# A change to a kernel

A Trainium2 kernel in raw Bass. Each change is traced through the code before it is run; then its result is given, and at the end why.

## The inputs

From the reference program:

~~~python
kernel_name = 'mk_conv_preact_d4_conv_nhwc256_a6b0e0'
~~~

The reference program's inputs, by name, type and shape:

~~~text
x: float32 [1, 64, 64, 256]
L0_conv_W1: float32 [256, 256, 1, 1]
L0_conv_W3: float32 [256, 256, 3, 3]
L0_conv_W5: float32 [256, 256, 5, 5]
L0_conv_Wdw: float32 [768, 1, 3, 3]
L0_conv_Wproj: float32 [256, 256, 1, 1]
L0_conv_temperature: float32 [8, 1, 1]
L1_conv_w1: float32 [3, 3, 256, 256]
L1_conv_b1: float32 [256]
L1_conv_w2: float32 [3, 3, 256, 256]
L1_conv_b2: float32 [256]
L2_conv_offset_w: float32 [3, 3, 256, 27]
L2_conv_offset_b: float32 [1, 1, 1, 27]
L2_conv_dcn_weight: float32 [256, 256, 3, 3]
L3_conv_mask_h: float32 [8, 64, 64]
L3_conv_mask_w: float32 [8, 64, 64]
L3_conv_Wq: float32 [256, 256]
L3_conv_bq: float32 [256]
L3_conv_Wk: float32 [256, 256]
L3_conv_bk: float32 [256]
L3_conv_Wv: float32 [256, 256]
L3_conv_bv: float32 [256]
L3_conv_Wlepe: float32 [5, 5, 1, 256]
L3_conv_blepe: float32 [256]
L3_conv_Wo: float32 [256, 256]
L3_conv_bo: float32 [256]
~~~

## The kernel

This version passes the check below. Parts that the changes do not touch are left out, as marked.

~~~python
import numpy as np
import concourse.bass as bass
from concourse import mybir
from contextlib import ExitStack
F32, F32R, F16 = mybir.dt.float32, mybir.dt.float32r, mybir.dt.float16
I32 = mybir.dt.int32
ALU = mybir.AluOpType
ACT = mybir.ActivationFunctionType
AX = mybir.AxisListType
ds = bass.ds
P = 128
SIDE = 64
PX = SIDE * SIDE
C = 256
CB = C // P
GROUP = 8
CH = 512
ROWS = CH // SIDE
NCH = PX // CH
HEADS, HD = 8, 32
HPB = P // HD
PAD5 = SIDE + 4
PAD3 = SIDE + 2
class Names:
    def __init__(self, nc, stack, stage):
        self.nc, self.stack, self.stage = nc, stack, stage
    def sb(self, name, shape, dt=F32):
        return self.stack.enter_context(self.nc.sbuf_tensor(f"{self.stage}_{name}", shape, dt))
    def ps(self, name, shape, dt=F32):
        return self.stack.enter_context(self.nc.psum_tensor(f"{self.stage}_{name}", shape, dt))
    def sem(self, name):
        return self.stack.enter_context(self.nc.semaphore(f"{self.stage}_{name}"))
# ... lines 33 to 45 left out
        self.shift = n.sb("gn_shift", [P, CB])
# ... lines 47 to 104 left out
TILE_ROWS = 4
# ... lines 106 to 114 left out
HALVES = (((0, 0), 0), ((1, 0), 0), ((1, 0), 1), ((0, 0), 1), ((1, 1), 0), ((0, 1), 0), ((1, 1), 1), ((0, 1), 1),
# ... lines 116 to 120 left out
ON_TENSOR = len(HALVES) - 1
# ... lines 122 to 124 left out
LATE = {"out": 0.9, "sums": 2.2, "invert": 0.8, "low": 2.2, "turn": 0.8, "image": 8.0, "raw": (4.5, 7.5), "pe": 22.0}
# ... lines 126 to 131 left out
    for u, (blk, pair) in enumerate(units):
# ... lines 133 to 195 left out
        start, _, engine, step = min((max(clock[engine], ready(step, *q[0])), place, engine, step)
                                     for engine, steps in queues.items()
                                     for place, (step, q) in enumerate(steps.items()) if q)
        at = queues[engine][step].pop(0)
# ... lines 200 to 202 left out
def conv_qkv(nc, x_dram, gm_dram, wq_dram, wk_dram, wv_dram, wdw_dram, heads_dram, pick_dram, ident_dram, q_dram,
             parts_dram, vt_dram):
    with ExitStack() as stack:
# ... lines 206 to 209 left out
        spare = n.sb("spare", [P, PX])
# ... lines 211 to 223 left out
        gm = n.sb("group_mean", [P, P])
        ident = n.sb("ident", [P, P])
# ... lines 226 to 231 left out
        gn = GroupNorm(n)
# ... lines 233 to 239 left out
        own = n.sem("dve_step")
# ... lines 241 to 250 left out
        summed = n.sem("summed")
# ... lines 252 to 276 left out
        with nc.Block() as block:
# ... lines 278 to 497 left out
            def _(dve):
# ... lines 499 to 587 left out
                def out(i):
# ... lines 589 to 597 left out
                    last = made_at.get((blk, h), [0] * TILE_ROWS)
                    if not pair:
                        dve.wait_ge(own, max(last))
                        for j, src, f in ((0, top, 4.5), (3, low, -4.5)):
                            ins = combine(y[j], src, f, y[j])
# ... lines 603 to 633 left out
                def tap(at, k):
# ... lines 635 to 637 left out
                    rows = SIDE // 2
                    y0, y1 = max(h * rows, -dy), min((h + 1) * rows, SIDE - dy)
                    x0, x1 = max(0, -dx), min(SIDE, SIDE - dx)
                    if kind == 0:
                        top = h * (SIDE - Q_ROWS)
                        src = padded(q_rows[:, :], SIDE)[:, y0 + dy - top:y1 + dy - top, x0 + dx:x1 + dx]
                    else:
                        src = padded(image(blk), SIDE)[:, y0 + dy:y1 + dy, x0 + dx:x1 + dx]
                    dst = padded(work[:, at % 2, :], SIDE)[:, y0 - h * rows:y1 - h * rows, x0:x1]
                    w = (wdws if kind else wdw)[:, kind * CB + ob, t:t + 1]
                    if t == 4:
# ... lines 649 to 657 left out
                        else:
                            dve.wait_ge(lowed, normed_halves.index(at - 2) + 1)
                            dve.wait_ge(highed, normed_halves.index(at - 2) + 1)
                        tapped[at % 2] = up(dve.tensor_scalar(dst, src, w, None, ALU.mult))
                    else:
                        dve.wait_ge(own, tapped[at % 2])
                        ins = dve.scalar_tensor_tensor(out=dst, in0=src, scalar=w, in1=dst, op0=ALU.mult, op1=ALU.add)
                        if t == 8:
                            ins.then_inc(deep, 1)
# ... lines 667 to 685 left out
                def diagonals():
                    dve.wait_ge(m_done, 2 * NU - 2)
                    for t in range(9):
                        ins = dve.tensor_scalar(diag[:, t, :], ident[:, :], wdws[:, HALVES[ON_TENSOR][0][0] * CB + CB - 1, t:t + 1],
                                                None, ALU.mult)
                    ins.then_inc(diagonals_made, 1)
                reads = 0
                for step, *at in order:
# ... lines 694 to 708 left out
                    elif step == "diagonals":
                        diagonals()
PARTS = 3
QC = 456
NB = PARTS * QC
NNB = 3
# ... lines 715 to 720 stand in the diff
        n = Names(nc, stack, "att")
        R = 8
        LAG = 5
        FOUR = 4
        FOURS = MT // FOUR
        TS = 4
        qs = n.sb("q_stack", [P, 2, PX], F16)
        ks = n.sb("k_stack", [P, 2, PX], F16)
        vs = [n.sb(f"v_stack{i}", [P, MT, HD]) for i in range(2)]
        e = n.sb("exp", [P, R, PARTS, QC])
# ... lines 731 to 734 left out
        affine = n.sb("affine", [P, NG, 2])
        scale, shift = affine[:, :, 0], affine[:, :, 1]
        cur = n.sb("affine_now", [P, 2, 2])
        spare = n.sb("spare", [P, 4])
        sc = n.ps("scores", [P, 2, PARTS, CH])
        pv = n.ps("pv", [P, 2, CH])
# ... lines 741 to 746 stand in the diff
        exped = n.sem("exped")
        summed = n.sem("pv_done")
        added = n.sem("exps_added")
        totaled = n.sem("exp_sums_done")
        pv_free = n.sem("pv_free")
        cur_ready = n.sem("affine_now_ready")
        stored = [n.sem(f"out_stored{i}") for i in range(2)]
        LOADS = 8
        STORES = PARTS + 1
        ADDS = FOUR - 1
        CLEARED = 7
        def adds_until(mt):
            return 1 + mt // FOUR * ADDS + max(mt % FOUR, 1)
        with nc.Block() as block:
# ... lines 761 to 772 stand in the diff
                    sp.wait_ge(pv_free, head * NNB + (nb + 3))
                    for c in range(PARTS):
                        sp.dma_start(o_dram[nb * PARTS + c, ds(head, 1), :, :].rearrange("h c n -> (h c) n"),
# ... lines 776 to 782 stand in the diff
                    for s in range(2):
                        for nb in range(NNB):
                            store(hp * 2 + s, nb, (s * NNB + nb) % 2)
                        load(hp * 2 + (2 + s), s)
# ... lines 787 to 796 stand in the diff
            @block.tensor
            def _(pe):
                def score_part(s, nb, mt, c):
                    for k in range(0, P, HD):
                        mm = pe.matmul(sc[k:k + HD, mt % 2, c, 0:QC],
                                       ks[:, s, mt * P + k:mt * P + k + HD],
                                       qs[:, s, BEGIN[nb] + c * QC:BEGIN[nb] + (c + 1) * QC], start=True, stop=True)
                    return mm
                def scores(s, nb, mt):
                    for c in range(PARTS):
                        mm = score_part(s, nb, mt, c)
                    mm.then_inc(scored, 1)
                def total(g, slot, i, c):
                    if c == 0:
# ... lines 811 to 826 stand in the diff
                        for c in range(PARTS):
                            mm = pe.matmul(pv[c * HD:(c + 1) * HD, slot, 0:QC], vs[s][:, mt, :],
                                           e[:, mt % R, c, :], start=mt == 0, stop=mt == MT - 1)
                        mm.then_inc(summed, 1)
                        if mt % FOUR < PARTS:
                            if mt < FOUR:
                                total(g - 1, 1 - slot, FOURS - 1, mt)
                            else:
# ... lines 835 to 847 stand in the diff
                            if nb == 0:
# ... lines 849 to 856 stand in the diff
            def _(act):
                rate = act.alloc_register("exp_scale")
                def exp(g, slot, mt):
                    act.activation(e[:, mt % R, :, :], sc[:, mt % 2, :, 0:QC], ACT.Exp, scale=rate,
                                   bias=cur[:, slot, 1:2]).then_inc(exped, 1)
                def body(g, slot):
                    act.reg_load(rate, scale[0:1, ds(g, 1)].bitcast(I32))
                    act.wait_ge(cur_ready, g + 1)
                    for mt in range(MT):
                        act.wait_ge(scored, g * MT + (mt + 1))
                        if not isinstance(g, int) or g * MT + mt >= R:
                            act.wait_ge(summed, g * MT + (mt + 1 - R))
# ... lines 869 to 884 stand in the diff
                dve.tensor_scalar(scale, temp[:, :], 1.0 / (UNIT_SCALE * UNIT_SCALE), None, ALU.mult).then_inc(tstep, 1)
                dve.tensor_scalar(shift, temp[:, :], -1.0, None, ALU.mult).then_inc(tstep, 1)
                dve.wait_ge(tstep, 2)
                dve.tensor_tensor(shift, shift, temp[:, :], ALU.max).then_inc(tstep, 1)
                dve.wait_ge(tstep, 3)
                dve.tensor_scalar(temp[:, :], shift, -1.0, SCORE_RANGE, ALU.mult, ALU.add).then_inc(tstep, 1)
                dve.wait_ge(tstep, 4)
                dve.tensor_scalar(shift, temp[:, :], 0.0, None, ALU.min).then_inc(tstep, 1)
# ... lines 893 to 895 left out
                dve.memset(pick[:, :, :].rearrange("p c d -> p (c d)")[:, 0:PARTS * HD:HD + 1], 1.0).then_inc(tstep, 1)
                dve.memset(four[:, TS - 1, :, :], 0.0).then_inc(added, 1)
                for i in range(2):
                    dve.memset(spare[:, i:i + 1], 0.0).then_inc(pv_free, 1)
                def put(g, slot):
                    dve.tensor_copy(cur[:, slot, :], affine[:, ds(g, 1), :].rearrange("p g a -> p (g a)")).then_inc(cur_ready, 1)
                def add(g, i):
# ... lines 903 to 905 left out
                    dve.wait_ge(exped, g * MT + (i * FOUR + 2))
                    if not isinstance(g, int) or g or i >= TS:
                        dve.wait_ge(totaled, g * (FOURS * PARTS) + (i - TS + 1) * PARTS + PARTS)
                    dve.tensor_tensor(t, e[:, at, :, :], e[:, at + 1, :, :], ALU.add).then_inc(added, 1)
                    for k in (2, 3):
                        dve.wait_ge(exped, g * MT + (i * FOUR + k + 1))
                        dve.wait_ge(added, done + (k - 1))
                        dve.tensor_tensor(t, t, e[:, at + k, :, :], ALU.add).then_inc(added, 1)
                def move(g, slot):
                    dve.wait_ge(totaled, g * (FOURS * PARTS) + (FOURS * PARTS + PARTS))
                    if not isinstance(g, int) or g >= 2:
                        dve.wait_ge(stored[slot], (g - slot) * (8 * STORES))
                    rows = slice(0, PARTS * HD + PARTS)
                    dve.tensor_copy(out[rows, slot, :], pv[rows, slot, 0:QC]).then_inc(pv_free, 1)
# ... lines 920 to 941 left out
SEG = M1 // C
NEWTON = 5
def project(nc, o_dram, sum_dram, w_dram, spread_dram, X, gn):
    with ExitStack() as stack:
# ... lines 946 to 964 left out
        added = n.sem("added")
# ... lines 966 to 975 left out
        with nc.Block() as block:
# ... lines 977 to 987 left out
            def _(dve):
                def add(c):
# ... lines 990 to 1045 left out
        self.sem, self.value = n.sem(name), 0
# ... lines 1047 to 1056 left out
        bias = n.sb("bias", [P, 2, CB])
# ... lines 1058 to 1060 left out
        rows = n.sb("row_sums", [1, 2, C])
# ... lines 1062 to 1068 left out
        ps_s = n.ps("ps_s", [P, 8])
        loaded = n.sem("loaded")
# ... lines 1071 to 1076 left out
        V = Count(n, "vector_done")
        A = Count(n, "scalar_done")
        at = {}
# ... lines 1080 to 1108 left out
                made("row", dve.tensor_copy(rows[0:1, 0, :], ps_r[0:1, :]))
# ... lines 1110 to 1225 left out
TAPS = 9
TAB = SIDE + 2
TILES = PX // P
OM = 3 * TAPS
OMW = 32
TOGETHER = P // OMW
# ... lines 1232 to 1244 left out
        mask = n.sb("mask", [P, TILES, TAPS])
# ... lines 1246 to 1250 left out
        ps_t = n.ps("ps_t", [P, 2, CH])
# ... lines 1252 to 1259 left out
        turned = n.sem("turned")
# ... lines 1261 to 1263 left out
        masked = n.sem("masked")
        V = Count(n, "vector_done")
        pair = table_dram[0:TAB * TAB, :].rearrange("(y x) (d c) -> d y x c", x=TAB, c=C)
# ... lines 1267 to 1398 left out
def deform(nc, ident, w, table_dram, X, IDX, CW, gn):
    with ExitStack() as stack:
# ... lines 1401 to 1403 left out
        GS = 15
        BATCH = 3
        VS = 6
        BANKS = 2
# ... lines 1408 to 1412 left out
        ps_v = n.ps("ps_v", [P, BANKS, 2, C])
        ps_t = n.ps("ps_t", [P, BANKS, 2, CB, P])
        ps_o = n.ps("ps_o", [P, 2, CB, CH])
        got = [n.sem(f"gathered{i}") for i in range(GS // BATCH)]
        first = n.sem("first_product")
        step = n.sem("step")
        turned = n.sem("turned")
        kept = n.sem("turned_moved")
        product = n.sem("product")
        added = n.sem("added")
# ... lines 1423 to 1444 left out
                def move(p):
                    gr, at = divmod(2 * p, GT * TAPS)
                    (gt, k), (gt2, k2) = divmod(at, TAPS), divmod(at + 1, TAPS)
                    if at == 0 and gr >= 2:
                        act.wait_ge(product, gr - 1)
                    act.wait_ge(turned, p + 1)
                    if gt == gt2:
                        act.activation(vt[:, gr % 2, k:k + 2, :, gt * P:(gt + 1) * P], ps_t[:, p % BANKS, :, :, :],
                                       ACT.Identity).then_inc(kept, 1)
                    else:
                        act.activation(vt[:, gr % 2, k, :, gt * P:(gt + 1) * P], ps_t[:, p % BANKS, 0, :, :], ACT.Identity)
                        act.activation(vt[:, gr % 2, k2, :, gt2 * P:(gt2 + 1) * P], ps_t[:, p % BANKS, 1, :, :],
                                       ACT.Identity).then_inc(kept, 1)
# ... lines 1458 to 1549 left out
UNIT = 16
UNITS = SIDE // UNIT
# ... lines 1552 to 1555 left out
SETS = CB * NCH // CHUNKS_AT_ONCE
# ... lines 1557 to 1564 left out
        self.V_, self.L = V_, L
        self.w = n.sb("w_local", [P, CB, LT])
        self.bias = n.sb("b_local", [P, CB, HPB])
        self.eye = n.sb("eye_folded", [P, HD])
# ... lines 1569 to 1572 left out
        self.summed = n.sem("local_summed")
# ... lines 1574 to 1623 left out
def qkv_linear(nc, gm, w_dram, b_dram, wl_dram, bl_dram, eye_dram, x3_dram, X, Q, K, V_, QT, gn, ahead):
    with ExitStack() as stack:
        n = Names(nc, stack, "lin")
        w = n.sb("w", [P, 3, CB, C])
        bias = n.sb("bias", [P, 3, CB])
# ... lines 1629 to 1632 left out
        loaded = n.sem("loaded")
        aside = n.sem("x_aside")
# ... lines 1635 to 1637 left out
        moved = n.sem("moved")
# ... lines 1639 to 1648 left out
        with nc.Block() as block:
# ... lines 1650 to 1664 left out
            def _(act):
                gn.scalar_std(act)
                act.wait_ge(gn.ready, 1)
                for c in range(NCH):
                    for b in range(CB):
                        act.activation(xn[:, b, c * CH:(c + 1) * CH], X[:, b, c * CH:(c + 1) * CH], ACT.Identity,
                                       scale=gn.scale[:, b:b + 1], bias=gn.shift[:, b:b + 1]).then_inc(normed, 1)
                act.wait_ge(loaded, 16 * 5)
                for i, (c, m, ob) in enumerate(work):
# ... lines 1674 to 1678 left out
                    ins = act.activation((Q, K, V_)[m][:, ob, c * CH:(c + 1) * CH], ps[:, i % 4, :], ACT.Identity,
                                         bias=bias[:, m, ob:ob + 1])
                    if m == 0 and ob == 0:
                        ins = act.activation(turned_lines(QT[:, :])[:, :, c * ROWS:(c + 1) * ROWS],
                                             padded(ps[:, i % 4, :], SIDE).rearrange("p y x -> p x y"), ACT.Identity,
                                             bias=bias[:, m, ob:ob + 1])
                    ins.then_inc(moved_act, 1)
# ... lines 1686 to 1688 left out
            def _(pe):
                gn.tensor_join(pe, ps_gn, gm[:, :])
                pe.wait_ge(loaded, 16 * 5)
# ... lines 1692 to 1706 left out
            def _(dve):
                gn.vector_affine(dve, ps_gn)
                dve.wait_ge(loaded, 16 * 5)
                local.diagonals(dve)
                for i, (c, m, ob) in enumerate(work):
# ... lines 1712 to 1717 left out
                    dve.tensor_scalar(out, ps[:, i % 4, :], bias[:, m, ob:ob + 1], KEY_SCALE if m == 1 else 1.0,
                                      ALU.add, ALU.mult).then_inc(moved, 1)
                    if i in SET_AFTER:
                        local.take_dve(dve, SET_AFTER.index(i))
def axial_attention(nc, ident, mask, x3_dram, Q, K, V_, QT, L, ahead):
    with ExitStack() as stack:
        n = Names(nc, stack, "axial")
# ... lines 1725 to 1731 stand in the diff
        SS = 2
        ps_s = n.ps("ps_s", [P, SS, CH])
        ps_t = n.ps("ps_t", [P, 2, CH])
# ... lines 1735 to 1741 stand in the diff
        probs = n.sem("probs")
# ... lines 1743 to 1748 stand in the diff
        passes = [(b, d) for d in range(2) for b in range(CB)]
        NP = len(passes)
        items = [(p, u, j) for p in range(NP) for u in range(UNITS) for j in range(HPB)]
        NI = UNITS * HPB
        N = len(items)
# ... lines 1754 to 1759 stand in the diff
        use_of_v, use_of_item, by = {}, {}, []
        for g in range(GROUPS):
            use_of_v[0, g] = len(by)
            by.append("act" if g % 2 == 0 else "dve")
        for i in range(N):
# ... lines 1765 to 1773 stand in the diff
            return u * UNIT + 4 * (g // 2) + 2 * r + g % 2
        def group_at(i):
            p, at = divmod(i, NI)
            return (p + 1, GROUP_AT.index(at)) if p + 1 < NP and at in GROUP_AT else None
        AHEAD = 2
        with nc.Block() as block:
            @block.sync
            def _(sp):
                load_ahead(sp, ahead, loaded)
                sp.wait_ge(scored, N)
                sp.dma_start(K[:, :, :], x3_dram).then_inc(loaded, 16)
# ... lines 1785 to 1791 stand in the diff
                    for u in range(UNITS):
# ... lines 1793 to 1813 stand in the diff
                    use = use_of_v[p, g]
                    if d == 1 and g == 0:
                        pe.wait_ge(line, 2 * UNITS * (b + 1))
                    if use >= 2:
                        wait_moved(pe, use - 2)
                    for t in range(4):
                        mm = pe.transpose(ps_t[:, use % 2, t * P:(t + 1) * P],
                                          V_[:, b, (4 * g + t) * P:(4 * g + t + 1) * P], ident[:, :])
                    mm.then_inc(turned, 1)
                def turn(i):
                    use = use_of_item[i]
                    pe.wait_ge(probs, i + 1)
                    wait_moved(pe, use - 2)
                    for t in range(4):
                        mm = pe.transpose(ps_t[:, use % 2, t * P:(t + 1) * P], e[:, i % R, t * P:(t + 1) * P], ident[:, :])
                    mm.then_inc(turned, 1)
                def values(i):
                    p, u, j = items[i]
                    unit = p * UNITS + u
                    wait_moved(pe, use_of_item[i])
                    if u == 0 and j == 0:
# ... lines 1835 to 1843 stand in the diff
                            k = slice((at % 2) * SIDE, (at % 2 + 1) * SIDE)
                            slot = (at % UNIT) // 2
                            mm = pe.matmul(ps_v[j * HD:(j + 1) * HD, unit % 2, at % 2, slot * SIDE:(slot + 1) * SIDE],
                                           turned_v[k, p % 2, at // 2, j * HD:(j + 1) * HD],
                                           pt[k, i % 2, (g // 2) * P + r * SIDE:(g // 2) * P + (r + 1) * SIDE],
                                           start=True, stop=True)
                    mm.then_inc(product, 1)
# ... lines 1851 to 1862 left out
                values(N - 1)
            @block.scalar
            def _(act):
                def exp(i):
                    act.wait_ge(maxed, i + 1)
                    if i >= R:
# ... lines 1869 to 1884 stand in the diff
                        act.wait_ge(turned, use + 1)
                        if p >= 2:
# ... lines 1887 to 1924 stand in the diff
                    dve.wait_ge(exped, i + 1)
                    dve.reciprocal(sm[:, i % R, :], sm[:, i % R, :]).then_inc(inverted, 1)
                    dve.wait_ge(inverted, i + 1)
                    dve.tensor_tensor(ev, ev, sm[:, i % R, :].unsqueeze(2).to_broadcast([P, 8, SIDE]),
# ... lines 1929 to 1939 stand in the diff
                        dve.wait_ge(turned, use + 1)
                        if p >= 2:
                            dve.wait_ge(product, NI * (p - 1))
                        dve.tensor_copy(turned_v[:, p % 2, 4 * g:4 * g + 4, :].rearrange("p t c -> p (t c)"),
                                        ps_t[:, use % 2, :]).then_inc(moved["dve"], 1)
                def add_lines(i):
# ... lines 1946 to 1956 stand in the diff
                for i in range(N):
                    if i + 1 < N:
                        first(i + 1)
                    if i:
                        if group_at(i - 1):
# ... lines 1962 to 1969 stand in the diff
    with ExitStack() as stack:
        n = Names(nc, stack, "out")
        ps = n.ps("ps", [P, 4, CH])
        done = n.sem("product_done")
        ready = n.sem("ready")
        stored = n.sem("stored")
        work = [(c, ob) for c in range(NCH) for ob in range(CB)]
        with nc.Block() as block:
# ... lines 1978 to 1994 left out
            def _(dve):
                for i, (c, ob) in enumerate(work):
                    dve.wait_ge(done, i + 1)
                    at = slice(c * CH, (c + 1) * CH)
                    dve.scalar_tensor_tensor(out=y[:, ob, at], in0=ps[:, i % 4, :], scalar=bias[:, ob:ob + 1],
                                             in1=x[:, ob, at], op0=ALU.add, op1=ALU.add).then_inc(ready, 1)
def conv_preact_kernel(nc, ins, out):
# ... lines 2002 to 2005 left out
    sums = nc.dram_tensor("attention_sums", (HEADS, NNB, PARTS, QC), F32, kind="Internal").ap()
    table = nc.dram_tensor("corner_table", (TAB * TAB + 1, 2 * C), F32, kind="Internal").ap()
    x3 = nc.dram_tensor("image3", (P, CB, PX), F32, kind="Internal").ap()
    conv_qkv(nc, ins["x"], ins["group_mean"], ins["w_q"], ins["w_k"], ins["w_v"], ins["w_depthwise"],
             ins["heads_of"], ins["pick_head"], ins["identity"], q0, parts, vt)
    with ExitStack() as stack:
        n = Names(nc, stack, "image")
        X = n.sb("x", [P, CB, PX])
        gm = n.sb("group_mean", [P, P])
        ident = n.sb("identity", [P, P])
# ... lines 2016 to 2018 left out
        gn = [GroupNorm(Names(nc, stack, f"layer{i}")) for i in (1, 2, 3)]
        project(nc, mixed, sums, ins["w_project"], ins["spread"], X, gn[0])
        with ExitStack() as inner:
            n = Names(nc, inner, "corners")
            IDX = n.sb("index", [P, TILES * TAPS], I32)
            CW = n.sb("weight", [P, TILES * TAPS, 4])
            w = n.sb("w_deform", [P, CB, TAPS, C])
            with ExitStack() as early:
# ... lines 2027 to 2034 left out
                offsets_and_table(nc, gm, ident, ow, obias, base, table, X, IDX, CW, gn[1])
            corners = table[:, :]
            deform(nc, ident, w, corners, X, IDX, CW, gn[2])
        with ExitStack() as inner:
            n = Names(nc, inner, "axial_in")
            Q = n.sb("q", [P, CB, PX])
# ... lines 2041 to 2051 stand in the diff
def _laid_out(a):
    def conv(w, rows):
        w = w[:, :, list(rows), :]
        taps = w.shape[2] * w.shape[3]
        return w.reshape(CB, P, CB, P, taps).transpose(0, 2, 3, 4, 1).reshape(CB, CB, P, taps * P)
    def linear(w):
        return w.reshape(CB, P, C).transpose(1, 0, 2)
    def channel(v):
        return v.reshape(CB, P).T
    tile, part, tap = np.meshgrid(np.arange(TILES), np.arange(P), np.arange(TAPS))
    positions = np.stack([2 * tile + part // SIDE + tap // 3, part % SIDE + tap % 3], 1)
    masks = np.stack([a["L3_conv_mask_w"], a["L3_conv_mask_h"]], 0).transpose(2, 0, 1, 3)
    chunks = NNB * PARTS
    spread = np.zeros((HEADS * chunks, chunks * CB, P), np.float32)
    for head in range(HEADS):
# ... lines 2067 to 2069 left out
    for head in range(HPB):
        pick[head, head * HD:(head + 1) * HD] = 1.0
    ins = {
# ... lines 2073 to 2084 left out
        "w_project": linear(a["L0_conv_Wproj"][:, :, 0, 0].T),
        "w_gate1": linear(a["L1_conv_w1"][1, 1]), "b_gate1": channel(a["L1_conv_b1"]),
        "w_gate2": linear(a["L1_conv_w2"][1, 1]), "b_gate2": channel(a["L1_conv_b2"]),
        "w_offset": np.pad(a["L2_conv_offset_w"].reshape(TAPS, CB, P, OM).transpose(2, 1, 0, 3),
                           ((0, 0), (0, 0), (0, 0), (0, OMW - OM))).reshape(P, CB, TAPS * OMW),
        "b_offset": np.tile(np.pad(a["L2_conv_offset_b"].reshape(OM), (0, OMW - OM)), TOGETHER).reshape(P, 1),
# ... lines 2091 to 2097 stand in the diff
    }
    return {k: np.ascontiguousarray(v) for k, v in ins.items()}
def kernel(**inputs):
    from concourse import bacc
    from concourse.bass_utils import run_bass_kernel_spmd
    nc = bacc.Bacc("TRN2", target_bir_lowering=False, num_devices=1)
    arrays = _laid_out({k: np.asarray(v) for k, v in inputs.items()})
    ins = {k: nc.dram_tensor(f"in_{k}", v.shape, mybir.dt.from_np(v.dtype), kind="ExternalInput").ap()
# ... lines 2106 to 2110 left out
~~~

## The check

Each version is built for the chip and then run in the instruction-level simulator with its race detector on. The run must end, and the outputs must be finite and agree with the reference within bounds. A version can fail by a data race, a semaphore race, a deadlock, NaN or inf, wrong values, a read of memory that it has not written, or a refusal by the build. The simulator fills memory that was never written with NaN and refuses most reads of bytes that still belong to an earlier tile.

## Change 1, to the kernel above

~~~diff
--- before.py
+++ after.py
@@ -715,6 +715,8 @@
 BEGIN = tuple(min(nb * NB, PX - NB) for nb in range(NNB))
 NG = HEADS * NNB
 SCORE_RANGE = 60.0
+Q_FIRST = PARTS * QC
+K_FIRST = 8 * P
 MT = PX // P
 def attention(nc, parts_dram, vt_dram, temp_dram, o_dram, sum_dram, ahead):
     with ExitStack() as stack:
@@ -741,6 +743,7 @@
         temp_loaded = n.sem("temp_loaded")
         tstep = n.sem("temp_step")
         loaded = [n.sem(f"stack_loaded{i}") for i in range(2)]
+        begun = n.sem("first_columns_loaded")
         ahead_loaded = n.sem("ahead_loaded")
         v_loaded = [n.sem(f"v_loaded{i}") for i in range(2)]
         scored = n.sem("scored")
@@ -761,12 +764,13 @@
             @block.sync
             def _(sp):
                 sp.dma_start(temp[:, :], temp_dram).then_inc(temp_loaded, 16)
-                def load(head, s):
+                def load_columns(head, s, q_columns, k_columns, sem):
                     at = head * HD
                     for i, (a, b) in enumerate(((0, 0), (0, 1), (1, 0), (1, 1))):
                         part = slice(i * HD, (i + 1) * HD)
-                        sp.dma_start(qs[part, s, :], parts_dram[0, a, ds(at, HD), :]).then_inc(loaded[s], 16)
-                        sp.dma_start(ks[part, s, :], parts_dram[1, b, ds(at, HD), :]).then_inc(loaded[s], 16)
+                        sp.dma_start(qs[part, s, q_columns], parts_dram[0, a, ds(at, HD), q_columns]).then_inc(sem, 16)
+                        sp.dma_start(ks[part, s, k_columns], parts_dram[1, b, ds(at, HD), k_columns]).then_inc(sem, 16)
+                def load_v(head, s):
                     sp.dma_start(vs[s][:, :, :].rearrange("p m c -> p (m c)"),
                                  vt_dram[ds(head, 1), :, :].rearrange("h p n -> (h p) n")).then_inc(v_loaded[s], 16)
                 def store(head, nb, slot):
@@ -776,7 +780,12 @@
                                      out[c * HD:(c + 1) * HD, slot, :]).then_inc(stored[slot], 16)
                     sp.dma_start(sum_dram[ds(head, 1), nb, :, :].rearrange("h c n -> (h c) n"),
                                  out[PARTS * HD:PARTS * HD + PARTS, slot, :]).then_inc(stored[slot], 16)
-                load(0, 0)
+                def load(head, s):
+                    load_columns(head, s, slice(0, PX), slice(0, PX), loaded[s])
+                    load_v(head, s)
+                load_columns(0, 0, slice(0, Q_FIRST), slice(0, K_FIRST), begun)
+                load_columns(0, 0, slice(Q_FIRST, PX), slice(K_FIRST, PX), loaded[0])
+                load_v(0, 0)
                 load(1, 1)
                 load_ahead(sp, ahead, ahead_loaded)
                 with sp.Fori(0, HEADS // 2 - 1) as hp:
@@ -787,10 +796,6 @@
                 for s in range(2):
                     for nb in range(NNB):
                         store(HEADS - 2 + s, nb, (s * NNB + nb) % 2)
-                    if s == 0:
-                        load(0, 0)
-                sp.wait_ge(loaded[0], 16 * LOADS * (HEADS // 2 + 1))
-                sp.wait_ge(v_loaded[0], 16 * (HEADS // 2 + 1))
                 sp.wait_ge(ahead_loaded, 16 * len(ahead))
                 for s in range(2):
                     sp.wait_ge(stored[s], 16 * STORES * (NG // 2))
@@ -811,16 +816,16 @@
                         pe.wait_ge(added, g * (FOURS * ADDS) + (1 + (i + 1) * ADDS))
                     pe.matmul(pv[PARTS * HD:P, slot, 0:QC], pick[:, c, :], four[:, i % TS, c, :],
                               start=i == 0 and c == 0, stop=i == FOURS - 1 and c == PARTS - 1).then_inc(totaled, 1)
-                def tiles(g, s, nb, s_next, nb_next, next_loaded=None):
+                def tiles(g, s, nb, s_next, nb_next, next_loaded=None, last=False):
                     slot = (s * NNB + nb) % 2
                     for mt in range(MT):
-                        ahead = mt + LAG
+                        ahead = min(mt + LAG, MT) if last else mt + LAG
                         if ahead == MT and next_loaded is not None:
                             pe.wait_ge(loaded[s_next], next_loaded)
-                        pe.wait_ge(exped, g * MT + (ahead - 1))
+                        pe.wait_ge(exped, g * MT + (max(ahead - 1, mt + 1)))
                         if ahead < MT:
                             scores(s, nb, ahead)
-                        else:
+                        elif not last:
                             scores(s_next, nb_next, ahead - MT)
                         if mt == 0:
                             pe.wait_ge(pv_free, g + 1)
@@ -835,13 +840,14 @@
                                 total(g, slot, mt // FOUR - 1, mt % FOUR)
                 pe.wait_ge(tstep, CLEARED)
                 pe.wait_ge(added, 1)
-                pe.wait_ge(loaded[0], 16 * LOADS)
+                pe.wait_ge(begun, 16 * LOADS)
                 for mt in range(LAG):
                     if mt >= 2:
                         pe.wait_ge(exped, mt - 1)
                     scores(0, 0, mt)
+                pe.wait_ge(loaded[0], 16 * LOADS)
                 pe.matmul(pv[PARTS * HD:P, 1, 0:QC], pick[:, 0, :], four[:, TS - 1, 0, :], start=True, stop=False)
-                with pe.Fori(0, HEADS // 2) as hp:
+                def pair(hp, last):
                     for s in range(2):
                         for nb in range(NNB):
                             g = hp * (2 * NNB) + (s * NNB + nb)
@@ -849,8 +855,13 @@
                                 pe.wait_ge(v_loaded[s], hp * 16 + 16)
                             if nb < NNB - 1:
                                 tiles(g, s, nb, s, nb + 1)
+                            elif last and s == 1:
+                                tiles(g, s, nb, s, nb, last=True)
                             else:
                                 tiles(g, s, nb, 1 - s, 0, (hp + (1 + s)) * (16 * LOADS))
+                with pe.Fori(0, HEADS // 2 - 1) as hp:
+                    pair(hp, False)
+                pair(HEADS // 2 - 1, True)
                 for c in range(PARTS):
                     total(NG - 1, 1, FOURS - 1, c)
             @block.scalar
@@ -869,16 +880,12 @@
                             act.wait_ge(added, g * (FOURS * ADDS) + (adds_until(mt) - R // FOUR * ADDS))
                         exp(g, slot, mt)
                 act.wait_ge(tstep, 5)
+                act.activation(spare[:, 2:3], shift[:, 0:1], ACT.Exp)
                 body(0, 0)
                 body(1, 1)
                 with act.Fori(0, NG // 2 - 1) as i:
                     for s in range(2):
                         body(i * 2 + (2 + s), s)
-                for mt in range(LAG - 2):
-                    act.wait_ge(scored, NG * MT + mt + 1)
-                    act.wait_ge(summed, NG * MT + mt + 1 - R)
-                    act.wait_ge(added, NG * FOURS * ADDS + adds_until(mt) - R // FOUR * ADDS)
-                    exp(NG, 0, mt)
             @block.vector
             def _(dve):
                 dve.wait_ge(temp_loaded, 16)
@@ -1725,7 +1732,7 @@
         R = 3
         turned_v = n.sb("turned_v", [P, 2, TILES, P])
         e = n.sb("e", [P, R, CH])
-        s = n.sb("s", [P, R, CH])
+        aside = n.sb("lines_aside", [P, 2, 2, CH])
         pt = n.sb("prob_turned", [P, 2, CH])
         mx = n.sb("max", [P, R, 8])
         sm = n.sb("sum", [P, R, 8])
@@ -1735,7 +1742,6 @@
         ps_v = n.ps("ps_v", [P, 2, 2, CH])
         loaded = n.sem("loaded")
         scored = n.sem("scored")
-        masked = n.sem("masked")
         maxed = n.sem("maxed")
         inverted = n.sem("inverted")
         exped = n.sem("exped")
@@ -1743,6 +1749,7 @@
         turned = n.sem("turned")
         moved = {"act": n.sem("turned_moved_by_act"), "dve": n.sem("turned_moved_by_dve")}
         product = n.sem("product")
+        taken = n.sem("lines_taken")
         line = n.sem("lines_moved")
         added = n.sem("lines_added")
         permuted = n.sem("permuted")
@@ -1754,6 +1761,7 @@
         GROUPS = TILES // 4
         GROUP_AT = (3, 5, 6, 8, 9, 11, 12, 14)
         COPIES = ((Q[:, 0, :], K[:, 0, :]), (K[:, 0, :], Q[:, 1, :]), (Q[:, 1, :], K[:, 1, :]))
+        COPY_AFTER = (UNITS - 1, UNITS, 2 * UNITS - 1)
         queries = (Q[:, 0, :], Q[:, 1, :], QT[:, :], K[:, 0, :])
         keys = (K[:, 0, :], K[:, 1, :], Q[:, 0, :], Q[:, 1, :])
         copies_needed = (0, 0, 1, 3)
@@ -1765,9 +1773,9 @@
             p = i // NI
             if p + 1 < NP and i % NI in GROUP_AT:
                 use_of_v[p + 1, GROUP_AT.index(i % NI)] = len(by)
-                by.append("act" if p + 1 == NP - 1 else "dve")
+                by.append("dve")
             use_of_item[i] = len(by)
-            by.append("act" if passes[p][1] == 1 and i % 2 == 1 else "dve")
+            by.append("dve")
         def wait_moved(eng, use):
             eng.wait_ge(moved[by[use]], by[:use + 1].count(by[use]))
         def group_line(u, g, r):
@@ -1785,7 +1793,8 @@
                 sp.wait_ge(loaded, 16 * (len(ahead) + 1))
             @block.gpsimd
             def _(pool):
-                for k, (dst, src) in enumerate(COPIES):
+                def copy(k):
+                    dst, src = COPIES[k]
                     pool.wait_ge(scored, NI if k < 2 else 2 * NI)
                     if k:
                         pool.wait_ge(permuted, UNITS * k)
@@ -1793,21 +1802,44 @@
                         pool.tensor_copy(turned_lines(dst)[:, u * UNIT:(u + 1) * UNIT, :],
                                          padded(src, SIDE).rearrange("p y x -> p x y")[:, u * UNIT:(u + 1) * UNIT, :]
                                          ).then_inc(permuted, 1)
+                for unit in range(NP * UNITS - 1):
+                    p, u = divmod(unit, UNITS)
+                    b, d = passes[p]
+                    pool.wait_ge(taken, unit + 1)
+                    for par in range(2):
+                        own = slice(u * UNIT + par, (u + 1) * UNIT, 2)
+                        got = aside[:, unit % 2, par, :]
+                        if d == 0:
+                            dst = V_[:, b, :].rearrange("p (x y) -> p y x", y=SIDE)[:, own, :]
+                            pool.tensor_copy(dst, got.rearrange("p (y x) -> p y x", x=SIDE)).then_inc(line, 1)
+                        else:
+                            dst = L[:, b, :].rearrange("p (y x) -> p x y", x=SIDE)[:, own, :]
+                            pool.tensor_tensor(dst, got.rearrange("p (x y) -> p x y", y=SIDE), dst, ALU.add).then_inc(line, 1)
+                    if unit in COPY_AFTER:
+                        copy(COPY_AFTER.index(unit))
             @block.tensor
             def _(pe):
                 def scores(i):
                     p, u, j = items[i]
+                    b, d = passes[p]
                     if i >= SS:
-                        pe.wait_ge(masked, i - SS + 1)
+                        pe.wait_ge(exped, i - SS + 1)
                     if u == 0 and j == 0 and copies_needed[p]:
                         pe.wait_ge(permuted, UNITS * copies_needed[p])
+                    for r in range(HPB):
+                        rows = slice(r * HD, (r + 1) * HD)
+                        for c in range(HPB):
+                            pe.matmul(ps_s[c * HD:(c + 1) * HD, i % SS, r * P:(r + 1) * P].rearrange("p (g k) -> p g k", k=SIDE),
+                                      ident[rows, rows],
+                                      mask[rows, c % 2, d, b * HPB + j, :].unsqueeze(1).to_broadcast([HD, 2, SIDE]),
+                                      start=r == 0, stop=False, tile_position=(r * HD, c * HD))
                     hd = slice(j * HD, (j + 1) * HD)
                     for g in range(8):
                         for r in range(2):
                             at = group_line(u, g, r)
                             px = slice(at * SIDE, (at + 1) * SIDE)
                             mm = pe.matmul(ps_s[r * SIDE:(r + 1) * SIDE, i % SS, g * SIDE:(g + 1) * SIDE],
-                                           queries[p][hd, px], keys[p][hd, px], start=True, stop=True)
+                                           queries[p][hd, px], keys[p][hd, px], start=False, stop=True)
                     mm.then_inc(scored, 1)
                 def turn_v(p, g):
                     b, d = passes[p]
@@ -1835,9 +1867,7 @@
                         for g in range(GROUPS - 2, GROUPS):
                             wait_moved(pe, use_of_v[p, g])
                     if j == 0 and unit >= 2:
-                        pe.wait_ge(line, 2 * min(unit - 1, CB * UNITS))
-                        if unit - 1 > CB * UNITS:
-                            pe.wait_ge(added, 2 * (unit - 1 - CB * UNITS))
+                        pe.wait_ge(taken, unit - 1)
                     for g in range(8):
                         for r in range(2):
                             at = group_line(u, g, r)
@@ -1869,16 +1899,9 @@
                         act.wait_ge(turned, use_of_item[i - R] + 1)
                     for g in range(8):
                         at = slice(g * SIDE, (g + 1) * SIDE)
-                        ins = act.activation(e[:, i % R, at], s[:, i % R, at], ACT.Exp, bias=mx[:, i % R, g:g + 1],
+                        ins = act.activation(e[:, i % R, at], ps_s[:, i % SS, at], ACT.Exp, bias=mx[:, i % R, g:g + 1],
                                              accum_out=sm[:, i % R, g:g + 1])
                     ins.then_inc(exped, 1)
-                def move(i):
-                    use = use_of_item[i]
-                    if by[use] == "act":
-                        act.wait_ge(turned, use + 1)
-                        if i >= 2:
-                            act.wait_ge(product, i - 1)
-                        act.activation(pt[:, i % 2, :], ps_t[:, use % 2, :], ACT.Identity).then_inc(moved["act"], 1)
                 def move_v(p, g):
                     use = use_of_v[p, g]
                     if by[use] == "act":
@@ -1887,38 +1910,24 @@
                             act.wait_ge(product, NI * (p - 1))
                         act.activation(turned_v[:, p % 2, 4 * g:4 * g + 4, :].rearrange("p t c -> p (t c)"),
                                        ps_t[:, use % 2, :], ACT.Identity).then_inc(moved["act"], 1)
-                def lines(i):
-                    p, u, j = items[i]
-                    b, d = passes[p]
-                    act.wait_ge(product, i + 1)
-                    for par in range(2):
-                        dst = V_[:, b, :].rearrange("p (x y) -> p y x", y=SIDE)[:, u * UNIT + par:(u + 1) * UNIT:2, :]
-                        act.activation(dst, ps_v[:, (p * UNITS + u) % 2, par, :].rearrange("p (y x) -> p y x", x=SIDE),
-                                       ACT.Identity).then_inc(line, 1)
+                def take(unit):
+                    act.wait_ge(product, HPB * (unit + 1))
+                    if unit >= 2:
+                        act.wait_ge(line, 2 * (unit - 1))
+                    act.activation(aside[:, unit % 2, :, :], ps_v[:, unit % 2, :, :], ACT.Identity).then_inc(taken, 1)
                 for g in range(GROUPS):
                     move_v(0, g)
                 for i in range(N):
                     exp(i)
-                    if i:
-                        if group_at(i - 1):
-                            move_v(*group_at(i - 1))
-                        move(i - 1)
-                    if i >= 2 and items[i - 1][2] == 0 and passes[items[i - 2][0]][1] == 0:
-                        lines(i - 2)
-                move(N - 1)
+                    if i >= 2 and items[i - 1][2] == 0:
+                        take((i - 1) // HPB - 1)
             @block.vector
             def _(dve):
                 def first(i):
                     dve.wait_ge(scored, i + 1)
                     if i >= R:
                         dve.wait_ge(exped, i - R + 1)
-                    p, u, j = items[i]
-                    b, d = passes[p]
-                    sv = s[:, i % R, :].rearrange("p (g k) -> p g k", k=SIDE)
-                    dve.tensor_tensor(sv, ps_s[:, i % SS, :].rearrange("p (g k) -> p g k", k=SIDE),
-                                      mask[:, d, b * HPB + j, :].unsqueeze(1).to_broadcast([P, 8, SIDE]),
-                                      ALU.add).then_inc(masked, 1)
-                    dve.wait_ge(masked, i + 1)
+                    sv = ps_s[:, i % SS, :].rearrange("p (g k) -> p g k", k=SIDE)
                     dve.tensor_reduce(mx[:, i % R, :], sv, AX.X, ALU.max, negate=True).then_inc(maxed, 1)
                 def second(i):
                     ev = e[:, i % R, :].rearrange("p (g k) -> p g k", k=SIDE)
@@ -1929,11 +1938,10 @@
                                       ALU.mult).then_inc(probs, 1)
                 def move(i):
                     use = use_of_item[i]
-                    if by[use] == "dve":
-                        dve.wait_ge(turned, use + 1)
-                        if i >= 2:
-                            dve.wait_ge(product, i - 1)
-                        dve.tensor_copy(pt[:, i % 2, :], ps_t[:, use % 2, :]).then_inc(moved["dve"], 1)
+                    dve.wait_ge(turned, use + 1)
+                    if i >= 2:
+                        dve.wait_ge(product, i - 1)
+                    dve.tensor_copy(pt[:, i % 2, :], ps_t[:, use % 2, :]).then_inc(moved["dve"], 1)
                 def move_v(p, g):
                     use = use_of_v[p, g]
                     if by[use] == "dve":
@@ -1946,11 +1954,11 @@
                     p, u, j = items[i]
                     b, d = passes[p]
                     dve.wait_ge(product, i + 1)
+                    dve.wait_ge(line, 2 * (i // HPB))
                     for par in range(2):
                         dst = L[:, b, :].rearrange("p (y x) -> p x y", x=SIDE)[:, u * UNIT + par:(u + 1) * UNIT:2, :]
                         dve.tensor_tensor(dst, ps_v[:, (p * UNITS + u) % 2, par, :].rearrange("p (x y) -> p x y", y=SIDE), dst,
                                           ALU.add).then_inc(added, 1)
-                    dve.wait_ge(added, 2 * (b * UNITS + u + 1))
                 first(0)
                 for g in range(GROUPS):
                     move_v(0, g)
@@ -1962,8 +1970,6 @@
                             move_v(*group_at(i - 1))
                         move(i - 1)
                     second(i)
-                    if i >= 2 and items[i - 1][2] == 0 and passes[items[i - 2][0]][1] == 1:
-                        add_lines(i - 2)
                 move(N - 1)
                 add_lines(N - 1)
 def output(nc, w, bias, out_dram, L, x, y):
@@ -2041,11 +2047,11 @@
             K = n.sb("k", [P, CB, PX])
             V = n.sb("v", [P, CB, PX])
             QT = n.sb("q_turned", [P, PX])
-            mask = n.sb("mask", [P, 2, HEADS, SIDE])
+            mask = n.sb("mask", [P, 2, 2, HEADS, SIDE])
+            qkv_linear(nc, gm, ins["w_linear"], ins["b_linear"], ins["w_local"], ins["b_local"],
+                       ins["eye_folded"], x3, X, Q, K, V, QT, gn[2], [(mask[:, :, :, :, :], ins["masks"])])
             w_out = n.sb("w_out", [P, CB, C])
             b_out = n.sb("b_out", [P, CB])
-            qkv_linear(nc, gm, ins["w_linear"], ins["b_linear"], ins["w_local"], ins["b_local"],
-                       ins["eye_folded"], x3, X, Q, K, V, QT, gn[2], [(mask[:, :, :, :], ins["masks"])])
             axial_attention(nc, ident, mask, x3, Q, K, V, QT, X,
                             [(w_out[:, :, :], ins["w_out"]), (b_out[:, :], ins["b_out"])])
             output(nc, w_out, b_out, out, X, K, Q)
@@ -2091,7 +2097,7 @@
         "w_deform": a["L2_conv_dcn_weight"].reshape(C, CB, P, TAPS).transpose(2, 1, 3, 0),
         "w_linear": np.stack([linear(a["L3_conv_" + k].T) for k in ("Wq", "Wk", "Wv")], 1),
         "b_linear": np.stack([channel(a["L3_conv_" + k]) for k in ("bq", "bk", "bv")], 1),
-        "masks": np.concatenate([masks, masks], 0),
+        "masks": np.tile(masks.reshape(2, HD, 2, HEADS, SIDE).transpose(1, 0, 2, 3, 4), (HPB, 1, 1, 1, 1)),
         "w_local": a["L3_conv_Wlepe"].reshape(LT, CB, P).transpose(2, 1, 0), "b_local": np.tile(channel(a["L3_conv_blepe"]).reshape(HPB, HD, CB).transpose(1, 2, 0), (HPB, 1, 1)),
         "eye_folded": np.tile(np.eye(HD, dtype=np.float32), (HPB, 1)),
         "w_out": linear(a["L3_conv_Wo"].T), "b_out": channel(a["L3_conv_bo"]),
~~~

### Trace

1. Hunks, in order.
- Attention constants: Q_FIRST = 3*456 = 1368, K_FIRST = 1024; new semaphore `begun`.
- SP: head 0 is loaded in two column ranges; the trailing `load(0, 0)` and its waits go.
- PE: `tiles` gains `last`; the loop runs three pairs and one peeled pair.
- ACT: a dummy Exp into `spare[:, 2:3]`; the NG tail of exps goes.
- Axial: `s` and `masked` go; `aside` [P,2,2,512] and `taken` come. All item moves go to DVE. Pool moves lines and runs `copy(k)` between them. PE writes the mask into ps_s; ACT reads ps_s; `take` evacuates ps_v.
- `add_lines` runs only for the last item.
- mask becomes [P,2,2,8,64]; w_out and b_out are allocated after qkv_linear; the host layout changes.

2. Are the first scores covered by `begun`? The early loop uses mt 0..4, so ks columns stop at 640, below 1024. qs columns are `BEGIN[0] + c*QC`, ending at 1368, exactly Q_FIRST. Eight DMAs give `begun` 128 = 16*LOADS. Later score reads follow `pe.wait_ge(loaded[0], 16 * LOADS)`. The two ranges are disjoint.

3. Do the loaded counts reach their thresholds? Slot 0 holds heads 0,2,4,6: four loads, 512. At hp=2, s=1 PE asks for (2+2)*128 = 512. Slot 1 at hp=3, s=0 asks for (3+1)*128 = 512, and heads 1,3,5,7 supply it. v_loaded asks 3*16+16 = 64, four loads. Every load is consumed, so the removed SP tail waits leave none in flight.

4. Last group, g=23. mt=0: ahead=5, waits exped 736+4. mt=26: ahead=31, scores(31) after exped 736+31-1, which frees bank 31%2. mt=28: ahead=32, waits 31 and issues no scores. mt=31: max(31,32)=32, so exp(31) is complete before its value matmul. ACT body ends at NG*MT exps, equal to the scores now issued; the removed tail matches the removed prefetch.

5. The dummy Exp reads shift after `tstep` 5; the steps are scale 1, shift 2, max 3, temp 4, min 5. It writes spare column 2, while the DVE memsets touch columns 0 and 1. No race or unwritten read.

6. Mask values. The host array is index (32, half, d, head, k), tiled four times along partitions. For output block c, `ident[rows, rows]` picks partition q of `mask[rows, c % 2, ...]`, giving original row (c%2)*32+q, which is (c*32+q) mod 64, the old layout. Columns r*128..r*128+127 are two groups of 64; r=0..3 fill 512. Correct.

7. Written bits. By the Trainium skill's PSUM page a start clears the bank in the written quadrant. r=0 starts in each quadrant c; r=1..3 find clear bits and overwrite. Score matmuls with `start=False` then add on all 512 columns. The second start in a quadrant never happens within an item. Arithmetic closes.

8. Does any pair of those mask matmuls collide? `tile_position=(r*HD, c*HD)` with r=0 and r=1 puts different row tiles into the same bank and quadrant, with no semaphore between. The Trainium skill's PSUM page says two such TensorE writes can raise a collision on the chip. `values` by contrast separates its row halves by `at % 2` banks. The columns written here are disjoint, and the later scores follow on the same in-order PE queue. A memory-ordering detector finds queue order; one that models row-tile concurrency would report B. This stays open as the largest risk.

9. ps_s lifetime. PE scores(i) waits exped i-1, so exp(i-2) has read the bank; that exp waited maxed, so DVE's reduce has read it too. First trip i=2: exped ≥ 1. Last i=63: exped ≥ 62. ACT on bank i%2 and DVE first(i+1) on the other do not meet. mx[i%3] is reused after exped i-2.

10. ps_v and aside. take is called at i=5,9,...,61, giving units 0..14. take(0) waits product 4; values of unit 2 wait taken 1; unit 15 waits taken 14, so slot 1 is clear of unit 13. take(2) waits line 2, so Pool has read aside slot 0. Pool's range is NP*UNITS-1 = 15 units, the same count. Unit 15 goes to DVE after product 64 and line 30.

11. Pool copies against the reads. copy(0) comes after unit 3, with scored 16, and writes Q0 once pass 0 has scored. copy(1) follows unit 4 and permuted 4, so K0 has been read. copy(2) follows unit 7, with scored 32 and permuted 8. Pass 2 needs permuted 4, pass 3 needs 12. SP's K load waits scored 64, after permuted 12.

12. Can this cycle? turn_v(2,0), near item 19, needs line 8, hence take(3) after exp(17), hence product 16. Those scores and values precede item 19. turn_v(3,0), near item 35, needs line 16, hence take(7) after exp(33). Scores 48 need copy(2), which follows unit 7. Exact PE loop lines 1851 to 1862 are left out, but AHEAD = 2 leaves slack. V_[:,0] is overwritten only after product 4, whose first values wait for the turned groups.

13. Moves. After the first eight uses `by` is all "dve"; DVE's `move` has no condition and items are all "dve". ACT keeps only groups 0,2,4,6 of pass 0. The counts agree.

14. Pool legality: aside, V_ and L are SBUF. The addition works in place within a partition and on disjoint lines, so no core reads another's output. DVE's last add has no wait after it; the removed waits leave its completion to the block's end, whose drain is not printed.

15. Axial bytes: X 32768, gm and ident 1024, Q/K/V 98304, QT 16384, mask 8192, w_out and b_out 2056, turned_v 32768, e 6144, aside 8192, pt 4096, mx and sm 192. Total 210120. Against about 212,800 that leaves about 2,700 for the three GroupNorms and left-out lines. PSUM is 2+2+4 = 8 banks. Space is tight, not shown to overflow. In qkv_linear the growth is 4096-2056 bytes.

16. Weighing: the counts, values and lifetimes close. The riskiest new access is PE's rewrite of ps_s, closed by `pe.wait_ge(exped, i - SS + 1)`. Left over are the row tiles sharing a bank, then unseen bytes. The forecast is a pass, with B as the main alternative.

Verdict before the run: it passes the check (chance of passing: 72 in 100).

### Result

The version failed with a data race.

~~~text
PsumBankConflict: PSUM bank conflict (core 0): PE WRITE(axial_ps_s) and the earlier PE WRITE(axial_ps_s) both use PSUM bank 0, partitions 0-31, and nothing orders them: the earlier instruction is PE instruction #15814 and engine PE is only synchronized with PE instructions through #15813. PSUM collision: two Tensor Engine matmuls from different row tiles (stationary operands at SBUF partitions 0 and 32, tiling mode 32x32) write the same PSUM bank quadrant (partitions 0-31 and 0-31) without ordering. The PE array runs different row tiles of one tiling mode concurrently; on trn2 this is NRT error 1004 (PSUM_COLLISION) at 4 or more fp32 columns per matmul and silently wrong sums at 1-2 columns.
Prior Instruction I-19430 :  PE Matmult out=[dt.float32@axial_ps_s_set:[[1024, 32], [1, 128]]] in=[dt.float32@axial_in_mask_set:[[2048, 32], [0, 2], [1, 64]], dt.float32@image_identity_set:[[128, 32], [1, 32]]] start_tensor_calc=True stop_tensor_calc=False tile_size=(32, 32) tile_position=(0, 0) 
Current Instruction I-19434 :  PE Matmult out=[dt.float32@axial_ps_s_set+128:[[1024, 32], [1, 128]]] in=[dt.float32@axial_in_mask_set+65536:[[2048, 32], [0, 2], [1, 64]], dt.float32@image_identity_set+4128:[[128, 32], [1, 32]]] start_tensor_calc=False stop_tensor_calc=False tile_size=(32, 32) tile_position=(32, 0) 
~~~

## Trying a fix

Step 8 found this: I-19430 at (0, 0) and I-19434 at (32, 0) are r=0 and r=1, c=0, in bank 0, partitions 0-31. Here row tile j alone is to write each item's mask and scores; mask's partition copies allow it, and later scores then match too.

~~~diff
--- before.py
+++ after.py
@@ -1827,12 +1827,10 @@
                     if u == 0 and j == 0 and copies_needed[p]:
                         pe.wait_ge(permuted, UNITS * copies_needed[p])
-                    for r in range(HPB):
-                        rows = slice(r * HD, (r + 1) * HD)
-                        for c in range(HPB):
-                            pe.matmul(ps_s[c * HD:(c + 1) * HD, i % SS, r * P:(r + 1) * P].rearrange("p (g k) -> p g k", k=SIDE),
-                                      ident[rows, rows],
-                                      mask[rows, c % 2, d, b * HPB + j, :].unsqueeze(1).to_broadcast([HD, 2, SIDE]),
-                                      start=r == 0, stop=False, tile_position=(r * HD, c * HD))
                     hd = slice(j * HD, (j + 1) * HD)
+                    for c in range(HPB):
+                        pe.matmul(ps_s[c * HD:(c + 1) * HD, i % SS, :].rearrange("p (g k) -> p g k", k=SIDE),
+                                  ident[hd, hd],
+                                  mask[hd, c % 2, d, b * HPB + j, :].unsqueeze(1).to_broadcast([HD, 8, SIDE]),
+                                  start=True, stop=False, tile_position=(j * HD, c * HD))
                     for g in range(8):
                         for r in range(2):
~~~

All writes of one item into its bank now come from row tile j, and items i and i-2 are separated by `exped`. Each quadrant gets one start over 512 columns, exactly one bank, so the scores add everywhere. Mask values, counts and space stay the same. The remaining risk is a fault hidden until now, such as the last `add_lines` without a wait or an order in the left-out lines. A pass is likely. Chance of passing: 82 in 100.

The patched version stopped with an error in the simulator.

~~~text
RuntimeError: I-19436: start=False matmul into axial_ps_s outside an open accumulation group in that PSUM bank (none started, already stopped, or the data belongs to another group): missing start=True?
~~~

### A second try, on top of the first

The first fault is gone: no conflict is reported now, and a second one that it hid shows. Counting from I-19430, the first mask matmul, one number per matmul, the four masks are I-19430 to I-19433. The scores begin at I-19434 (g=0, r=0) and I-19435 (g=0, r=1), so I-19436 is g=1, r=0. The change turned the score line to `start=False` but kept `stop=True`, so I-19434 closed the group that the masks of c=0 and c=1 opened in partitions 0-63, and I-19436 finds none open. I-19435 passed because it writes partitions 64-127. The repair tried here keeps each half's group open through g=7. The stop belongs on that last score of each r, while the mask starts stay as they are. No other printed line of the change uses `start=False`.

~~~diff
--- before.py
+++ after.py
@@ -1838,5 +1838,5 @@
                             px = slice(at * SIDE, (at + 1) * SIDE)
                             mm = pe.matmul(ps_s[r * SIDE:(r + 1) * SIDE, i % SS, g * SIDE:(g + 1) * SIDE],
-                                           queries[p][hd, px], keys[p][hd, px], start=False, stop=True)
+                                           queries[p][hd, px], keys[p][hd, px], start=False, stop=g == 7)
                     mm.then_inc(scored, 1)
                 def turn_v(p, g):
~~~

Every item now opens one group per quadrant with the masks, adds eight scores to each partition half, and stops both halves at g=7, before `scored` is raised and DVE or ACT reads. Item i+2 starts afresh after `exped`. No count or byte changes. Later parts of the axial stage have not run yet, so an unwaited last addition or a hidden order may still fail. A pass stays likely. Chance of passing: 82 in 100.

The patched version passed the check.

The run confirms that the two patches together remove both refusals and keep the values in bounds; the patched version was not run on a chip. Moving each item's mask writes to one row tile cures the collision. The mask stays on TensorE, in four matmuls per item in place of sixteen. The stop patch, taken alone, only satisfies the simulator's check on groups; a chip would do the same with or without it.

## Why change 1 failed

By the Trainium skill's PSUM page, different row tiles may not access one PSUM bank and quadrant at the same time, and software must order them; disjoint columns do not help. Before the change, all score matmuls of an item started at the one row tile `j*HD`, and reuse of a bank waited on `masked`. A chip would be harmed, with a collision error at this width; this kernel was not run on one.

The second fault has its own rule, shown by the run: here the simulator refuses a `start=False` matmul where no accumulation group is open. Before the change every score matmul opened and closed its own group with `start=True, stop=True`. Once the mask opens the group, only the last score into a partition half may close it. By the same page the flag that ends a group has no observable effect on hardware, so this slip alone would not change a chip's sums.

The trace in hindsight. Step 8 found the exact pair and left it open, but weighed it too lightly: "The columns written here are disjoint, and the later scores follow on the same in-order PE queue." Neither point answers a rule that goes by bank and quadrant. The printed `tile_position=(r*HD, c*HD)` with bank `i % SS` met that rule's condition in the first item, and step 16 still forecast a pass. Step 16 also called PE's rewrite of `ps_s` the riskiest new access and closed it by the `exped` wait, but that wait orders items two apart, not two mask matmuls of one item.

Step 7, "Arithmetic closes", leaned on r=0 having cleared the bits before r=1 writes, which needs the same missing order. It followed the written bits but not the groups: it checked `start=False` on the scores and passed over their `stop=True`. The first try's forecast, "so the scores add everywhere", holds by the written bits but repeated that omission, so the simulator still refused it.

To carry over. When a change issues TensorE matmuls from more than one row tile, list bank and output quadrant for each row tile. Two row tiles of one tiling mode that share both, with no wait or explicit drain that orders them, are a PSUM conflict even at disjoint columns and in queue order. When a matmul becomes `start=False`, also find which matmul opens its group and let only the last one stop it.
